# A change to a kernel

A Trainium2 kernel in raw Bass. Each change is traced through the code before it is run; then its result is given, and at the end why.

## The inputs

From the reference program:

~~~python
kernel_name = 'mk_adaln_d1_jaxref_r4_8c4886'
_drawn_inputs = setup_inputs
def setup_inputs(seed: int=0):
    np.random.seed(seed)
    _w = jnp.asarray
    def _L0_attn_setup():
        import jax, jax.numpy as jnp
        import numpy as np
        B, S, D = (4, 512, 256)
        key = jax.random.key(seed)
        k1, k2 = jax.random.split(key)
        x = jax.random.normal(k1, (B, S, D), dtype=jnp.float32)
        W = jax.random.normal(k2, (2 * D, D), dtype=jnp.float32) * 0.02
        return {'x': x, 'W': W}
    _L0_attn_in = _L0_attn_setup()
    def _L0_ffn_setup():
        import jax, jax.numpy as jnp
        import numpy as np
        H = 256
        I = 128
        E = 32
        TOP_K = 6
        N_GROUP = 8
        TOPK_GROUP = 4
        SCALE = 2.5
        N_SHARED = 2
        SI = I * N_SHARED
        B, S = (2, 256)
        key = jax.random.key(seed)
        ks = jax.random.split(key, 8)
        x = jax.random.normal(ks[0], (B, S, H), jnp.float32)
        gate_weight = jax.random.normal(ks[1], (E, H), jnp.float32) * 0.02
        e_score_correction_bias = jax.random.normal(ks[2], (E,), jnp.float32) * 0.01
        experts_gate_up = jax.random.normal(ks[3], (E, 2 * I, H), jnp.float32) * 0.02
        experts_down = jax.random.normal(ks[4], (E, H, I), jnp.float32) * 0.02
        shared_gate_w = jax.random.normal(ks[5], (SI, H), jnp.float32) * 0.02
        shared_up_w = jax.random.normal(ks[6], (SI, H), jnp.float32) * 0.02
        shared_down_w = jax.random.normal(ks[7], (H, SI), jnp.float32) * 0.02
        return {'x': x, 'gate_weight': gate_weight, 'e_score_correction_bias': e_score_correction_bias, 'experts_gate_up': experts_gate_up, 'experts_down': experts_down, 'shared_gate_w': shared_gate_w, 'shared_up_w': shared_up_w, 'shared_down_w': shared_down_w}
    _L0_ffn_in = _L0_ffn_setup()
    _L0_c = _w((lambda *s: np.random.randn(*s).astype(np.float32) * 0.05)(8, 256))
    _L0_wmod = _w((lambda *s: np.random.randn(*s).astype(np.float32) * 0.05)(256, 6 * 256) * 256 ** (-0.5))
    _d = {'L0_attn_x': _L0_attn_in['x'], 'L0_attn_W': _L0_attn_in['W'], 'L0_ffn_gate_weight': _L0_ffn_in['gate_weight'], 'L0_ffn_e_score_correction_bias': _L0_ffn_in['e_score_correction_bias'], 'L0_ffn_experts_gate_up': _L0_ffn_in['experts_gate_up'], 'L0_ffn_experts_down': _L0_ffn_in['experts_down'], 'L0_ffn_shared_gate_w': _L0_ffn_in['shared_gate_w'], 'L0_ffn_shared_up_w': _L0_ffn_in['shared_up_w'], 'L0_ffn_shared_down_w': _L0_ffn_in['shared_down_w'], 'L0_c': _L0_c, 'L0_wmod': _L0_wmod}
    _x0 = _d['L0_attn_x']
    _d['L0_attn_x'] = jax.random.normal(jax.random.fold_in(jax.random.key(seed), 1), (8, 512, 256), dtype=_x0.dtype)
    del _x0
    return _d
def setup_inputs(seed=0):
    import zlib
    import numpy as np
    out = dict(_drawn_inputs(seed))
    spreads = {}
    factors = {'L0_ffn_gate_weight': 8.0,
     'L0_ffn_e_score_correction_bias': 8.0,
     'L0_ffn_experts_gate_up': 8.0,
     'L0_ffn_experts_down': 8.0,
     'L0_ffn_shared_gate_w': 8.0,
     'L0_ffn_shared_up_w': 8.0,
     'L0_ffn_shared_down_w': 8.0}
    for name, (base, spread) in spreads.items():
        noise = np.random.default_rng([zlib.crc32(name.encode()), seed]).standard_normal(out[name].shape)
        drawn = base * np.exp(spread * noise) if base else spread * noise
        out[name] = jnp.asarray(drawn.astype(out[name].dtype))
    for name, factor in factors.items():
        out[name] = (out[name] * factor).astype(out[name].dtype)
    return out
~~~

## The kernel

This version passes the check below. Parts that the changes do not touch are left out, as marked.

~~~python
from contextlib import ExitStack
import concourse.bass as bass
from concourse import mybir
P = 128
ALU = mybir.AluOpType
ACT = mybir.ActivationFunctionType
AX = mybir.AxisListType
F32 = mybir.dt.float32
BF16 = mybir.dt.bfloat16
I32 = mybir.dt.int32
U32 = mybir.dt.uint32
LN_EPS = 1e-5
MIN_GATE = 0.25
MASKED = -1e30
N_GROUP, TOPK_GROUP, TOP_K, ROUTE_SCALE = 8, 4, 6, 2.5
SA, CA, GA, SB, CB, GB = range(6)
# ... lines 17 to 20 left out
def build_adaln_block(nc, x, wT, gateT, bias, guT, dnT, sguT, sdnT, cT, wmod, out):
    B, S, D = x.shape
    E = gateT.shape[1]
    I = dnT.shape[1]
    SI = sdnT.shape[0]
    KD = D // P
    KI = SI // P
    NT = S // P
    T = B * S
    NM = 6 * D
# ... lines 31 to 33 left out
    ROW = D + 3 * TOP_K
    BLOCKS = T * TOP_K // P + E
    NH = -(-BLOCKS // P)
# ... lines 37 to 39 left out
    with ExitStack() as ctx:
        def sb(name, shape, dt=F32):
            return ctx.enter_context(nc.sbuf_tensor(name, shape, dt))
        def sem(name):
            return ctx.enter_context(nc.semaphore(name))
        xs = sb("xs", [P, B * NT, D])
        gu_s = sb("gu_s", [P, KD, E, 2 * I])
        dn_s = sb("dn_s", [P, E, D])
        sgu_s = sb("sgu_s", [P, KD, 2 * SI])
        sdn_s = sb("sdn_s", [P, KI, D])
        gb_all = sb("gb_all", [P, B, D])
        ident = sb("ident", [P, P])
# ... lines 52 to 55 left out
        before = sb("before", [P, N_GROUP, N_GROUP])
        experts_iota = sb("experts_iota", [P, E])
        area = sb("area", [P, E])
        block_no = sb("block_no", [P, NH])
# ... lines 60 to 62 left out
        def early(free, parts=P):
            view = dn_s[:].rearrange("p e d -> p (e d)")[0:parts, taken[0]:taken[0] + free]
# ... lines 65 to 72 stand in the diff
        pT_s = [early(NT * P) for p in (0, 1)]
        gateT_s = sb("gateT_s", [P, KD, E])
        bias_s = sb("bias_s", [P, 1, E])
# ... lines 76 to 82 stand in the diff
        shift = sb("shift", [P, 2 * NT])
        modT = sb("modT", [P, 4, KD, B])
        rs_v, rs_y, rs_a, rs_b = (sb(f"rs_{n}", [P, 2 * NT]) for n in "vyab")
        rs_i = sb("rs_i", [P, 2 * NT], I32)
        h = [sb(f"h{p}", [P, NT, D]) for p in (0, 1)]
        rows = [sb(f"rows{p}", [P, NT, ROW]) for p in (0, 1)]
        hT = sb("hT", [P, KD, S])
        KT = sb("KT", [P, KD, S])
        V = sb("V", [P, NT, D])
        h2T = sb("h2T", [P, KD, S])
# ... lines 93 to 123 left out
        blocks_i = sb("blocks_i", [P, E], I32)
# ... lines 125 to 130 left out
        slot = sb("slot", [P, 1])
        row_f = sb("row_f", [P, 1])
        expert_f = sb("expert_f", [P, 1])
        table_f = sb("table_f", [P, NH + 1])
# ... lines 135 to 143 stand in the diff
        yb = [h[n // NT][:, n % NT, :] for n in range(XG)]
        xgT = [V[:, n, :] for n in (0, 1)]
        sg = [h2T[:, 0, P * n:P * (n + 1)] for n in (0, 1)]
        hs = [h2T[:, 0, P * (n + 2):P * (n + 3)] for n in (0, 1)]
        hsT = [h2T[:, 1, P * n:P * (n + 1)] for n in (0, 1)]
        found = sb("found", [P, XG, 2])
        match = sb("match", [P, 2, 2, TOP_K])
# ... lines 151 to 164 stand in the diff
        experts_loaded = sem("experts_loaded")
        down_loaded = sem("down_loaded")
        c_loaded = sem("c_loaded")
        wmod_first = sem("wmod_first")
# ... lines 169 to 186 stand in the diff
        choose_steps = sem("choose_steps")
        place_steps = sem("place_steps")
        rank_steps = sem("rank_steps")
        share_steps = sem("share_steps")
# ... lines 191 to 198 stand in the diff
        h_turned = sem("h_turned")
# ... lines 200 to 210 left out
        o_scaled = sem("o_scaled")
        x2_ready = sem("x2_ready")
        h2_ready = sem("h2_ready")
        h2_turned = sem("h2_turned")
# ... lines 215 to 257 left out
        def apart(eng):
            eng.sem_inc(waits_apart, 1)
        def run_batches(eng, front, attention):
            front(0, 0, 0)
            attention(0, 0, 0, False, True)
            attention(1, 0, 1, True, True)
            with eng.Fori(1, B // 2 - 1) as m:
                attention(2 * m, m, 0, True, True)
                attention(2 * m + 1, m, 1, True, True)
            attention(B - 2, B // 2 - 1, 0, True, True)
            attention(B - 1, B // 2 - 1, 1, True, False)
# ... lines 269 to 272 left out
        def first_slot(b):
            return 0 if isinstance(b, int) and b == 0 else NT
        def chain(eng, steps, base):
            done = [0]
            def link(ins):
                done[0] += 1
                ins.then_inc(steps, 1)
                eng.wait_ge(steps, base + done[0])
            link.done = done
            return link
# ... lines 283 to 304 left out
        def tile_of(buf, b, i):
            return buf[:, bass.ds(NT * b + i, 1), :].rearrange("p a d -> p (a d)")
# ... lines 307 to 336 left out
        def _(sp):
            pieces = lambda a: a.rearrange("(k p) n -> p k n", p=P)
            sp.dma_start(cT_s[:], pieces(cT)).then_inc(c_loaded, 16)
            sp.dma_start(wmod_s[:, :, 0:2 * D], pieces(wmod)[:, :, 0:2 * D]).then_inc(wmod_first, 16)
            for b in range(2):
                sp.dma_start(xs[:, NT * b:NT * (b + 1), :],
                             x[b].rearrange("(t p) d -> p t d", p=P)).then_inc(x_loaded[b], 16)
            sp.dma_start(wT_s, pieces(wT)).then_inc(w_loaded, 16)
# ... lines 345 to 380 stand in the diff
            sp.wait_ge(table_ready, 1)
            store_table(sp, 0, 0, P)
            store_table(sp, 1, 0, SURE - P)
# ... lines 384 to 390 left out
            def first_rows_of_turn(q):
                _, regs = nc.values_load_multi_w_load_instructions(
                    start_row[0:1, bass.ds(q * XG, XG)], (mybir.EngineType.SP,), min_val=0, max_val=ROWS - P)
# ... lines 394 to 396 left out
                if pads_left:
# ... lines 398 to 400 left out
                    for row in last_rows:
                        sp.dma_start(sorted_dram[bass.ds(row, P), :], pad[:]).then_inc(padded, 16)
            def load_rows(i, q, n, at):
# ... lines 404 to 408 left out
                sp.dma_start(xg[n], sorted_dram[bass.ds(first_row[at], P), :]).then_inc(xg_loaded[n], 16)
# ... lines 410 to 433 left out
        def _(pool):
# ... lines 435 to 451 left out
            g.affine_select(out=causal[:], in_=causal[:], compare_op=ALU.is_ge, fill=MASKED, base=0,
# ... lines 453 to 459 left out
                   ).then_inc(pool_const, 1)
# ... lines 461 to 481 stand in the diff
                        g.indirect_dma_start(
                            out=sorted_dram[:, :], out_offset=bass.IndirectOffsetOnAxis(
                                ap=pos[p][:, t, j:j + 1].bitcast(U32), axis=0),
                            in_=rows[p][:, t, :], in_offset=None).then_inc(scattered[p], 16)
            def add_share(b):
                pool.wait_ge(share_gated, b + 1)
                apart(pool)
                for c in range(NT // 2):
# ... lines 490 to 512 stand in the diff
                apart(pool)
                pool.wait_ge(y_ready, i + 1)
                apart(pool)
                g.indirect_dma_start(
                    out=y_dram[:, :], out_offset=bass.IndirectOffsetOnAxis(ap=dest[n][:, 0:1].bitcast(U32), axis=0),
                    in_=yb[n], in_offset=None, bounds_check=T * TOP_K - 1, oob_is_err=False
                    ).then_inc(y_scattered[n], 16)
                if isinstance(i, int) and i < NT:
# ... lines 521 to 527 left out
            def gate(n, m, k):
# ... lines 529 to 532 left out
            def add_x(n, m, k):
                pool.wait_ge(gated, n + 1)
                apart(pool)
                g.tensor_tensor(tile_of(xs, 0, n), tile_of(xs, 0, n), yg[k], ALU.add).then_inc(out_ready, 1)
            run_tiles(pool, [third, gate, add_x])
        @block.tensor
        def _(pe):
            mm = nc.tensor.matmul
            def turn_h(b, p):
                pe.wait_ge(front_normal, NT * b + NT)
                if isinstance(b, int) and b == 0:
                    turned_to = [bank[1], bank[4]]
                else:
                    turned_to = bank
                if not (isinstance(b, int) and b < 2):
# ... lines 548 to 554 stand in the diff
            def turned_modulation(n):
                for k in range(KD):
                    for kk in range(KD):
                        last = mm(modT_bank[MODT[n] // 2][:, MODT[n] % 2, k, :], wmod_s[:, kk, D * n + P * k:D * n + P * (k + 1)],
                                  silu_c[:, kk, :], start=(kk == 0), stop=(kk == KD - 1))
                return last
# ... lines 561 to 577 stand in the diff
                    turn_h(b, p)
                pe.wait_ge(hT_ready, KD * b + KD)
                if not (isinstance(b, int) and b < 2):
                    pe.wait_ge(rank_read, b - 1)
                for c in range(KD):
                    for k in range(KD):
                        last = mm(bank[2 + c][:], wT_s[:, k, P * c:P * (c + 1)], hT[:, k, :],
                                  start=(k == 0), stop=(k == KD - 1))
                    last.then_inc(kt_mm, 1)
                for t in range(NT):
                    if t % 2 == 0:
                        pe.wait_ge(KT_ready, KD * b + t // 2 + 1)
                    for k in range(KD):
                        last = mm(bank[2 + t // 2][:, D * (t % 2):D * (t % 2 + 1)], hT[:, k, P * t:P * (t + 1)],
# ... lines 592 to 603 stand in the diff
                        if c == 0 and n == 0 and k == 0:
                            pe.wait_ge(esigT_ready, b + 1)
                            apart(pe)
                            for t in range(NT):
                                turned = nc.tensor.transpose(bank[0][:, E * t:E * (t + 1)],
                                                             esigT[:, P * t:P * (t + 1)], ident[0:E, 0:E])
                            turned.then_inc(esig_turned, 1)
# ... lines 611 to 616 stand in the diff
                                  sdn_s[:, c, :], start=(c == 0), stop=(c == KI - 1))
                last.then_inc(share_down, 1)
            def rank_of(b):
# ... lines 620 to 622 left out
                mm(bank[2][:, 0:NT * E], earlier[:], flat, start=True, stop=False, skip_group_check=True)
                for t in range(1, NT):
                    mm(bank[2][:, E * t:E * NT], ones_bf[:], flat[:, 0:E * (NT - t)], start=False, stop=(t == NT - 1),
# ... lines 626 to 636 left out
            def attention(b, m, p, late, more):
# ... lines 638 to 643 left out
                def attend(i):
# ... lines 645 to 647 left out
                    elif i < NT - 1:
                        pe.wait_ge(o_scaled, NT * b + i)
                    for j in range(i + 1):
                        last = mm(attended_in(i)[:, 0:D], pT_s[i % 2][:, P * j:P * (j + 1)], V[:, j, :], start=(j == 0),
                                  stop=(j == i))
                    last.then_inc(attended, 1)
                if not late:
# ... lines 655 to 660 stand in the diff
                    share(b - 1, 0)
# ... lines 662 to 664 left out
                if late:
# ... lines 666 to 669 left out
                if late:
# ... lines 671 to 676 left out
                if more:
                    front(b + 1, None, 1 - p)
# ... lines 679 to 696 stand in the diff
            share(B - 1, 1)
# ... lines 698 to 703 left out
            def load_expert(i, q, n, at):
                pe.reg_load(expert_reg[n], expert_row[0:1, bass.ds(i, 1)])
            def turn_rows(i, q, n, at):
# ... lines 707 to 719 left out
            def turn_hidden(i, q, n, at):
                pe.wait_ge(hs_ready, i + 1)
                nc.tensor.transpose(bank[4 + n % 2][:, 0:P], hs[n % 2], ident[:]).then_inc(hs_turned, 1)
            def down(i, q, n, at):
                e = pe.snap(expert_reg[n], min_val=0, max_val=E - 1)
                pe.wait_ge(hsT_ready, i + 1)
                if not (isinstance(i, int) and i < 2):
                    pe.wait_ge(y_ready, i - 1)
                mm(bank[6 + n % 2][:, 0:D], hsT[n % 2], dn_s[:, bass.ds(e, 1), :].rearrange("p a n -> p (a n)"),
# ... lines 729 to 732 left out
        def _(act):
            a = nc.scalar.activation
# ... lines 735 to 758 stand in the diff
            def front(b, m, p):
                if isinstance(b, int) and b == 0:
                    act.wait_ge(modT_ready, 1)
                for k in range(KD):
                    act.wait_ge(h_turned, KD * b + k + 1)
                    apart(act)
                    turned = [bank[1], bank[4]][k] if isinstance(b, int) and b == 0 else bank[k]
                    modulate(hT[:, k, :], turned[:], b, k, CA, SA).then_inc(hT_ready, 1)
# ... lines 767 to 777 stand in the diff
            def attention(b, m, p, late, more):
                def exps(i):
# ... lines 780 to 783 left out
                    a(probs[i % 2][:, 0:keys], bank[4 + i % 2][:, 0:keys], ACT.Exp, bias=negmax[:, i:i + 1],
                      accum_out=rowsum[:, i:i + 1]).then_inc(probs_ready, 1)
                def copy_turned(i):
# ... lines 787 to 789 left out
                    copy(pT_s[i % 2][:, 0:P * (i + 1)], turned_in(i)[:, 0:P * (i + 1)]).then_inc(pT_ready, 1)
# ... lines 791 to 796 stand in the diff
                if late:
# ... lines 798 to 800 left out
                if more:
# ... lines 802 to 804 left out
                if more:
                    front(b + 1, m + 1 if p == 1 else m, 1 - p)
                else:
                    normal_rows(b, p, m)
                if isinstance(b, int) and b == 0:
                    act.wait_ge(modT_ready, 2)
                for k in range(KD):
                    act.wait_ge(h2_turned, KD * b + k + 1)
                    apart(act)
# ... lines 814 to 821 stand in the diff
                act.wait_ge(xg_turned, i + 1)
                if not (isinstance(i, int) and i < 2):
                    act.wait_ge(gu_mm, i - 1)
                copy(xgT[n % 2], bank[n % 2][:, 0:D]).then_inc(xgT_ready, 1)
            def silu(i, q, n, at):
                act.wait_ge(gu_mm, i + 1)
                if not (isinstance(i, int) and i < 2):
                    act.wait_ge(hs_ready, i - 1)
                a(sg[n % 2], bank[2 + n % 2][:, 0:I], ACT.Silu).then_inc(silu_ready, 1)
            def copy_hidden(i, q, n, at):
# ... lines 832 to 834 left out
                copy(hsT[n % 2], bank[4 + n % 2][:, 0:P]).then_inc(hsT_ready, 1)
            run_blocks(act, [copy_rows, silu, copy_hidden], [0, 1, 2])
            def store(n, m, k):
                act.wait_ge(out_ready, n + 1)
                apart(act)
# ... lines 840 to 842 left out
        def _(dve):
            v = nc.vector
            dve.wait_ge(exp_c_ready, 1)
            link = chain(dve, silu_c_steps, 0)
            link(v.tensor_scalar(sig_c[:], sig_c[:], 1.0, None, ALU.add))
            link(v.reciprocal(sig_c[:], sig_c[:]))
# ... lines 849 to 856 stand in the diff
                for t in range(NT):
                    last = v.bn_stats(st[:, t, :], tile_of(xs, elements[0], t))
                link(last)
                apart(dve)
                if len(elements) > 1:
                    dve.wait_ge(sums_ahead, k + 1)
                    apart(dve)
# ... lines 864 to 870 left out
                for step in range(NEWTON):
                    link(v.tensor_tensor(rs_a[:, 0:n], y, y, ALU.mult))
                    link(v.scalar_tensor_tensor(out=rs_b[:, 0:n], in0=rs_a[:, 0:n], scalar=-0.5, in1=var,
                                                op0=ALU.mult, op1=ALU.mult))
                    link(v.scalar_tensor_tensor(out=y, in0=rs_b[:, 0:n], scalar=1.5, in1=y,
                                                op0=ALU.add, op1=ALU.mult))
                assert link.done[0] == STAT_STEPS, link.done
                v.scalar_tensor_tensor(out=shift[:, 0:n], in0=mv[:, 0:n, 0], scalar=-1.0, in1=y, op0=ALU.mult,
                                       op1=ALU.mult).then_inc(stats_ready, 1)
            def sum_ahead(b):
# ... lines 881 to 931 stand in the diff
                dve.wait_ge(esig_turned, b + 1)
                link(v.tensor_scalar(esig[:].rearrange("p t e -> p (t e)"), bank[0][:, 0:NT * E], 1.0, None, ALU.add))
                link(v.reciprocal(scores[:], esig[:]))
                link(v.tensor_tensor(sfc[:], scores[:], bias_s[:].to_broadcast([P, NT, E]), ALU.add))
# ... lines 936 to 939 left out
                other = gs[:].rearrange("p t (a o) -> p t a o", a=1).to_broadcast(pairs)
                this = gs[:].rearrange("p t (g a) -> p t g a", a=1).to_broadcast(pairs)
# ... lines 942 to 999 left out
            def share(b, c):
# ... lines 1001 to 1007 left out
                v.scalar_tensor_tensor(out=sh[:, c, :], in0=th[:], scalar=0.5, in1=bank[3][:], op0=ALU.mult,
                                       op1=ALU.mult).then_inc(share_hidden, 1)
            def gate_share(b):
                dve.wait_ge(share_down, b + 1)
                gb = tile_of(gb_all, 0, b).rearrange("p (a d) -> p a d", a=1).to_broadcast([P, 2, D])
                halves = [sh[:, c, :].rearrange("p (a d) -> p a d", a=2) for c in range(NT // 2)]
                for c in range(NT // 2):
                    last = v.tensor_tensor(halves[c], bank[c][:].rearrange("p (a d) -> p a d", a=2), gb, ALU.mult)
                last.then_inc(share_gated, 1)
            def attention(b, m, p, late, more):
                def row_max(b, i):
                    dve.wait_ge(scored, NT * b + i + 1)
                    v.tensor_reduce(negmax[:, i:i + 1], bank[4 + i % 2][:, 0:P * (i + 1)], AX.X, ALU.max, negate=True
# ... lines 1021 to 1035 stand in the diff
                    share(b - 1, 0)
                    choose_experts(b - 1, 1 - p, link)
                else:
                    row_max(b, 0)
# ... lines 1040 to 1048 stand in the diff
                row_max(b, 3)
                output(1)
                if late:
                    read_ranks(b - 1)
                if late:
                    gate_share(b - 1)
                output(2)
                if not (isinstance(b, int) and (b == 0 or b >= B - 2)):
                    sum_ahead(b + 2)
                output(3)
                if isinstance(b, int) and b == 0:
                    dve.wait_ge(gb_loaded, 16)
                    apart(dve)
                    dve.wait_ge(x_rest_loaded, 16 * (B - 2))
                    apart(dve)
                    sum_ahead(2)
                dve.wait_ge(x2_ready, NT * b + NT)
                apart(dve)
                dve.wait_ge(front_normal, NT * (b + 2) if more else NT * B)
                apart(dve)
                if late:
                    dve.wait_ge(norm2_normal, NT * b)
                    apart(dve)
                statistics(b + 1, [b] if isinstance(b, int) and b >= B - 2 else [b, b + 2])
# ... lines 1073 to 1091 stand in the diff
                table_link(v.tensor_tensor(rows_of[:], base[:], area[:], ALU.subtract))
                table_link(v.tensor_scalar(blocks_i[:], rows_of[:], float(rounding), None, ALU.add))
# ... lines 1094 to 1150 left out
            def find_dest(i, q, n, at):
                dve.wait_ge(xg_loaded[n], 16 * (q + 1))
                apart(dve)
                v.scalar_tensor_tensor(out=match[:, n % 2],
# ... lines 1155 to 1157 left out
                                       op0=ALU.is_equal, op1=ALU.mult).then_inc(dest_steps, 1)
# ... lines 1159 to 1164 left out
            def hidden(i, q, n, at):
# ... lines 1166 to 1168 left out
                v.tensor_tensor(hs[n % 2], sg[n % 2], bank[2 + n % 2][:, I:2 * I], ALU.mult).then_inc(hs_ready, 1)
# ... lines 1170 to 1203 left out
~~~

## The check

Each version is built for the chip and then run in the instruction-level simulator with its race detector on. The run must end, and the outputs must be finite and agree with the reference within bounds. A version can fail by a data race, a semaphore race, a deadlock, NaN or inf, wrong values, a read of memory that it has not written, or a refusal by the build. The simulator fills memory that was never written with NaN and refuses most reads of bytes that still belong to an earlier tile.

## Change 1, to the kernel above

~~~diff
--- before.py
+++ after.py
@@ -65,8 +65,9 @@
             taken[0] += free
             return view
         wT_s = early(KD * 2 * D).rearrange("p (k n) -> p k n", k=KD)
-        mod = early(NM, B)
-        sign = early(2 * D, B).rearrange("p (j d) -> p j d", j=2)
+        normal_x = early(NT * D).rearrange("p (t d) -> p t d", t=NT)
+        gates = early(2 * D, B)
+        sign = early(2 * D, B)
         t1 = early(D)
         t2 = [early(D) for n in (0, 1)]
         probs = [early(S) for p in (0, 1)]
@@ -76,7 +77,7 @@
         cT_s = sb("cT_s", [P, KD, B])
         silu_c = sb("silu_c", [P, KD, B])
         sig_c = sb("sig_c", [P, KD, B])
-        bc = [sb(f"bc{p}", [P, 5, D]) for p in (0, 1)]
+        ga_all = sb("ga_all", [P, B, D])
         pad = sb("pad", [P, ROW])
         st = sb("st", [P, 2 * NT, 6])
         mv = sb("mv", [P, 2 * NT, 2])
@@ -135,9 +136,9 @@
         table_e = sb("table_e", [P, NH + 1], I32)
         table_r = sb("table_r", [P, NH + 1], I32)
         base_i = sb("base_i", [P, E], I32)
-        expert_row = bc[0][0:1, 0, 0:NH * P].bitcast(I32)
-        start_row = bc[0][0:1, 1, 0:NH * P].bitcast(I32)
-        expert_bc = bc[0][:, 2, 0:NH * P]
+        expert_row = ga_all[0:1, 0, 0:NH * P].bitcast(I32)
+        start_row = ga_all[0:1, 1, 0:NH * P].bitcast(I32)
+        expert_bc = ga_all[:, 2, 0:NH * P]
         hT_row, KT_row = (buf[:].rearrange("p k s -> p (k s)") for buf in (hT, KT))
         xg = [rows[0][:, n, :] for n in range(NT)] + [hT_row[:, ROW * n:ROW * (n + 1)] for n in range(3)] + \
              [KT_row[:, 0:ROW]]
@@ -151,14 +152,14 @@
         dest = [sb(f"place{n}", [P, 1], I32) for n in range(XG)]
         wmod_s = gu_s[:, 0, 0:KD * NM // (2 * I), :].rearrange("p a n -> p (a n)").rearrange(
             "p (k n) -> p k n", k=KD)
-        mod_dram = nc.dram_tensor("mod_dram", [B, NM], F32)
+        gate_dram = nc.dram_tensor("gate_dram", [2, B, D], F32)
         sorted_dram = nc.dram_tensor("sorted_dram", [ROWS, ROW], F32)
         y_dram = nc.dram_tensor("y_dram", [T * TOP_K, D], F32)
         expert_dram = nc.dram_tensor("expert_dram", [NH * P], I32)
         start_dram = nc.dram_tensor("start_dram", [NH * P], I32)
         expert_f_dram = nc.dram_tensor("expert_f_dram", [NH * P], F32)
         bank = [ctx.enter_context(nc.psum_tensor(f"bank{i}", [P, 512], F32)) for i in range(8)]
-        mod_bank = [bank[0], bank[6], bank[7]]
+        gate_bank = bank[7]
         modT_bank = [bank[n][:, 0:2 * KD * B].rearrange("p (j k b) -> p j k b", j=2, k=KD) for n in (3, 5)]
         MODT = {SA: 0, CA: 1, SB: 2, CB: 3}
         w_loaded = sem("w_loaded")
@@ -169,18 +170,18 @@
         wmod_rest = sem("wmod_rest")
         x_loaded = [sem("x_loaded0"), sem("x_loaded1")]
         x_rest_loaded = sem("x_rest_loaded")
-        mod_first_ready = sem("mod_first_ready")
-        bc_first = [sem("bc_first0"), sem("bc_first1")]
-        mod_stored = sem("mod_stored")
-        bc_loaded = [sem("bc_loaded0"), sem("bc_loaded1")]
+        gate_mm = sem("gate_mm")
+        gate_steps = sem("gate_steps")
+        gates_ready = sem("gates_ready")
+        gates_stored = sem("gates_stored")
+        ga_loaded = sem("ga_loaded")
+        h_returned = sem("h_returned")
+        rows_returned = sem("rows_returned")
         gb_loaded = sem("gb_loaded")
         pool_const = sem("pool_const")
         consts_ready = sem("consts_ready")
         exp_c_ready = sem("exp_c_ready")
         silu_c_steps = sem("silu_c_steps")
-        mod_mm = sem("mod_mm")
-        mod_steps = sem("mod_steps")
-        mod_ready = sem("mod_ready")
         sums_ahead = sem("sums_ahead")
         stat_steps = sem("stat_steps")
         attend_steps = sem("attend_steps")
@@ -191,8 +192,6 @@
         modT_mm = sem("modT_mm")
         modT_ready = sem("modT_ready")
         stats_ready = sem("stats_ready")
-        h_scaled = sem("h_scaled")
-        rows_scaled = sem("rows_scaled")
         front_normal = sem("front_normal")
         norm2_normal = sem("norm2_normal")
         h_ready = sem("h_ready")
@@ -345,36 +344,20 @@
             sp.dma_start(wmod_s[:, :, 2 * D:], pieces(wmod)[:, :, 2 * D:]).then_inc(wmod_rest, 16)
             sp.dma_start(gateT_s[:], pieces(gateT)).then_inc(w_loaded, 16)
             sp.dma_start(bias_s[:, 0, :], bias.partition_broadcast(P)).then_inc(w_loaded, 16)
-            sp.wait_ge(mod_first_ready, 1)
-            sp.dma_start(mod_dram[:, 0:2 * D], mod[:, 0:2 * D]).then_inc(mod_stored, 16)
-            sp.wait_ge(mod_stored, 16)
-            for b in range(2):
-                sp.dma_start(bc[b][:, 0:2, :].rearrange("p a d -> p (a d)"),
-                             mod_dram[b, 0:2 * D].partition_broadcast(P)).then_inc(bc_first[b], 16)
-            sp.wait_ge(mod_ready, 1)
-            sp.dma_start(mod_dram[:, 2 * D:], mod[:, 2 * D:]).then_inc(mod_stored, 16)
-            sp.wait_ge(mod_stored, 16 * 2)
-            for b in range(2):
-                sp.dma_start(bc[b][:, 2:, :].rearrange("p a d -> p (a d)"),
-                             mod_dram[b, 2 * D:GB * D].partition_broadcast(P)).then_inc(bc_loaded[b], 16)
+            sp.wait_ge(gates_ready, 1)
+            for j in range(2):
+                sp.dma_start(gate_dram[j], gates[:, D * j:D * (j + 1)]).then_inc(gates_stored, 16)
+            sp.wait_ge(gates_stored, 16 * 2)
+            sp.dma_start(ga_all[:], gate_dram[0].partition_broadcast(P)).then_inc(ga_loaded, 16)
             for b in range(2, B):
                 sp.dma_start(xs[:, NT * b:NT * (b + 1), :],
                              x[b].rearrange("(t p) d -> p t d", p=P)).then_inc(x_rest_loaded, 16)
-            sp.dma_start(gb_all[:], mod_dram[:, GB * D:].partition_broadcast(P)).then_inc(gb_loaded, 16)
+            sp.dma_start(gb_all[:], gate_dram[1].partition_broadcast(P)).then_inc(gb_loaded, 16)
             sp.dma_start(sgu_s[:], sguT.rearrange("(k p) n -> p k n", p=P)).then_inc(experts_loaded, 16)
             sp.dma_start(sdn_s[:], sdnT.rearrange("(k p) n -> p k n", p=P)).then_inc(experts_loaded, 16)
             for k in range(KD):
                 sp.dma_start(gu_s[:, k], guT[:, P * k:P * (k + 1), :].rearrange("e p n -> p e n")
                              ).then_inc(experts_loaded, 16)
-            with sp.Fori(1, B // 2) as m:
-                for p in (0, 1):
-                    sp.wait_ge(h2_ready, 2 * m + p - 1)
-                    apart(sp)
-                    sp.wait_ge(bc_loaded[p], 16 * m)
-                    apart(sp)
-                    sp.dma_start(bc[p][:].rearrange("p a d -> p (a d)"),
-                                 mod_dram[bass.ds(2 * m + p, 1), 0:GB * D].rearrange("a n -> (a n)")
-                                 .partition_broadcast(P)).then_inc(bc_loaded[p], 16)
             sp.wait_ge(o_scaled, NT * B)
             sp.wait_ge(x2_ready, NT * B)
             sp.dma_start(dn_s[:], dnT.rearrange("e p n -> p e n")).then_inc(down_loaded, 16)
@@ -461,21 +444,10 @@
             pool.wait_ge(pool_const, 2)
             g.tensor_copy(base[:], area[:])
             g.tensor_copy(ident_bf[:], ident[:]).then_inc(consts_ready, 1)
-            def all_tiles(vector):
-                return vector.rearrange("p (a d) -> p a d", a=1).to_broadcast([P, NT, D])
-            def shift_h(b, p):
-                pool.wait_ge(h_scaled, b + 1)
-                apart(pool)
-                g.tensor_tensor(h[p][:], h[p][:], all_tiles(bc[p][:, SA, :]), ALU.add).then_inc(h_ready, 1)
-            def shift_rows(b, p):
-                pool.wait_ge(rows_scaled, b + 1)
-                apart(pool)
-                g.tensor_tensor(rows[p][:, :, 0:D], rows[p][:, :, 0:D], all_tiles(bc[p][:, SB, :]), ALU.add
-                                ).then_inc(h2_ready, 1)
             def scatter(b, p, tiles, columns=range(TOP_K)):
                 pool.wait_ge(pos_ready, b + 1)
                 apart(pool)
-                pool.wait_ge(h2_ready, b + 1)
+                pool.wait_ge(h2_ready, 2 * (b + 1))
                 apart(pool)
                 for t in tiles:
                     for j in columns:
@@ -490,23 +462,18 @@
                     two = xs[:, bass.ds(NT * b + 2 * c, 2), :]
                     last = g.tensor_tensor(two, two, sh[:, c, :].rearrange("p (a d) -> p a d", a=2), ALU.add)
                 last.then_inc(share_added, 1)
-            def first_batch(b, m, p):
-                shift_h(b, p)
+            def front(b, m, p):
+                pass
             def attention(b, m, p, late, more):
                 if not (isinstance(b, int) and b < 2):
                     scatter(b - 2, p, LATER)
                 if late:
                     add_share(b - 1)
-                    shift_rows(b - 1, 1 - p)
-                if more:
-                    shift_h(b + 1, 1 - p)
-                if late:
                     scatter(b - 1, 1 - p, SOONER)
             SOONER, LATER = range(NT - 1), range(NT - 1, NT)
-            run_batches(pool, first_batch, attention)
+            run_batches(pool, front, attention)
             scatter(B - 2, B % 2, LATER)
             add_share(B - 1)
-            shift_rows(B - 1, (B - 1) % 2)
             scatter(B - 1, (B - 1) % 2, range(NT // 2))
             def scatter_outputs(i, q, n, at):
                 pool.wait_ge(dest_ready, i + 1)
@@ -548,7 +515,7 @@
                     pe.wait_ge(share_gated, b - 1)
                 for k in range(KD):
                     for t in range(NT):
-                        last = nc.tensor.transpose(turned_to[k][:, P * t:P * (t + 1)], h[p][:, t, P * k:P * (k + 1)],
+                        last = nc.tensor.transpose(turned_to[k][:, P * t:P * (t + 1)], normal_x[:, t, P * k:P * (k + 1)],
                                                    ident[:])
                     last.then_inc(h_turned, 1)
             pe.wait_ge(silu_c_steps, 3)
@@ -561,17 +528,16 @@
             pe.wait_ge(wmod_first, 16)
             turned_modulation(SA)
             turned_modulation(CA).then_inc(modT_mm, 1)
-            for c in range(NM // 512):
-                if c == 1:
-                    pe.wait_ge(consts_ready, 1)
-                    turn_h(0, 0)
-                    pe.wait_ge(wmod_rest, 16)
-                    turned_modulation(SB)
-                    turned_modulation(CB).then_inc(modT_mm, 1)
+            pe.wait_ge(consts_ready, 1)
+            turn_h(0, 0)
+            pe.wait_ge(wmod_rest, 16)
+            for j, n in enumerate((GA, GB)):
                 for k in range(KD):
-                    last = mm(mod_bank[c][0:B, :], silu_c[:, k, :], wmod_s[:, k, 512 * c:512 * (c + 1)],
+                    last = mm(gate_bank[0:B, D * j:D * (j + 1)], silu_c[:, k, :], wmod_s[:, k, D * n:D * (n + 1)],
                               start=(k == 0), stop=(k == KD - 1))
-                last.then_inc(mod_mm, 1)
+            last.then_inc(gate_mm, 1)
+            turned_modulation(SB)
+            turned_modulation(CB).then_inc(modT_mm, 1)
             pe.wait_ge(w_loaded, 16 * 3)
             def front(b, m, p):
                 if not (isinstance(b, int) and b == 0):
@@ -592,12 +558,24 @@
                                   wT_s[:, k, D:2 * D], start=(k == 0), stop=(k == KD - 1))
                     if t % 2 == 1:
                         last.then_inc(v_mm, 1)
+            def back(source, bank_of, tiles):
+                for t in tiles:
+                    for k in range(KD):
+                        at = D * (t % 2) + P * k
+                        last = nc.tensor.transpose(bank_of[:, at:at + P], source[:, k, P * t:P * (t + 1)], ident[:])
+                return last
+            def back_h(b):
+                back(hT, bank[6], range(0, 2)).then_inc(h_returned, 1)
+                back(hT, bank[1], range(2, 4)).then_inc(h_returned, 1)
             def share(b, c):
                 if c == 0:
                     pe.wait_ge(V_ready, 2 * (b + 1) + 2 if not (isinstance(b, int) and b == B - 1) else 2 * B)
                 else:
                     pe.wait_ge(share_hidden, KI * b + c)
                 for n in range(2):
+                    if c == 0 and n == 1:
+                        pe.wait_ge(h2_ready, 2 * b + 1)
+                        back(h2T, bank[1], range(2, 4)).then_inc(rows_returned, 1)
                     for k in range(KD):
                         last = mm(bank[2 + n][:], sgu_s[:, k, SI * n + P * c:SI * n + P * (c + 1)], h2T[:, k, :],
                                   start=(k == 0), stop=(k == KD - 1))
@@ -611,6 +589,7 @@
                 last.then_inc(share_mm, 1)
             def share_out(b):
                 pe.wait_ge(share_hidden, KI * b + KI)
+                pe.wait_ge(h2_ready, 2 * b + 2)
                 for t in range(NT):
                     for c in range(KI):
                         last = mm(bank[t // 2][:, D * (t % 2):D * (t % 2 + 1)], sh[:, c, P * t:P * (t + 1)],
@@ -655,6 +634,8 @@
                     score(b, 0)
                     pe.wait_ge(modT_ready, 2)
                     score(b, 1)
+                    back_h(b)
+                    pe.wait_ge(h_ready, 2)
                 if late:
                     if isinstance(b, int) and b == 1 or not isinstance(b, int) or b:
                         pe.wait_ge(experts_loaded, 16 * (2 + KD))
@@ -679,18 +660,22 @@
                     score(b + 1, 0)
                     pe.wait_ge(o_scaled, NT * (b + 1))
                     score(b + 1, 1)
+                    back_h(b + 1)
                 pe.wait_ge(norm2_normal, NT * b + NT)
                 if late and not more:
                     pe.wait_ge(share_gated, b)
                 for k in range(KD):
+                    if more and k == 1:
+                        pe.wait_ge(h_ready, 2 * (b + 2))
                     for t in range(NT):
-                        last = nc.tensor.transpose(bank[k][:, P * t:P * (t + 1)], rows[p][:, t, P * k:P * (k + 1)],
+                        last = nc.tensor.transpose(bank[k][:, P * t:P * (t + 1)], normal_x[:, t, P * k:P * (k + 1)],
                                                    ident[:])
                     last.then_inc(h2_turned, 1)
                 pe.wait_ge(h2T_ready, KD * b + KD)
                 for k in range(KD):
                     last = mm(bank[7][0:E, :], gateT_s[:, k, :], h2T[:, k, :], start=(k == 0), stop=(k == KD - 1))
                 last.then_inc(logits_mm, 1)
+                back(h2T, bank[1], range(0, 2)).then_inc(rows_returned, 1)
             run_batches(pe, front, attention)
             pe.wait_ge(rank_read, B - 1)
             share(B - 1, 0)
@@ -735,24 +720,36 @@
             copy = nc.scalar.copy
             act.wait_ge(c_loaded, 16)
             a(sig_c[:], cT_s[:], ACT.Exp, scale=-1.0).then_inc(exp_c_ready, 1)
-            def normal(b, slot, out, ready):
+            def normal(b, slot, ready):
                 for t in range(NT):
-                    a(out[:, t, 0:D], tile_of(xs, b, t), ACT.Identity, bias=shift[:, slot + t:slot + t + 1],
+                    a(normal_x[:, t, :], tile_of(xs, b, t), ACT.Identity, bias=shift[:, slot + t:slot + t + 1],
                       scale=rs_y[:, slot + t:slot + t + 1]).then_inc(ready, 1)
             def normal_front(b, p):
                 if not (isinstance(b, int) and b < 2):
                     act.wait_ge(stats_ready, b)
-                    act.wait_ge(o_scaled, NT * (b - 1))
                 else:
                     act.wait_ge(stats_ready, 1)
+                if not (isinstance(b, int) and b < 1):
+                    act.wait_ge(h2_turned if not (isinstance(b, int) and b == 1) else h_turned,
+                                KD * (b - 1) if not (isinstance(b, int) and b == 1) else KD)
                 apart(act)
-                normal(b, first_slot(b), h[p], front_normal)
+                normal(b, first_slot(b), front_normal)
             def normal_rows(b, p, m):
                 act.wait_ge(stats_ready, b + 2)
+                apart(act)
+                normal(b, 0, norm2_normal)
+            def return_h(b, p):
                 if not (isinstance(b, int) and b < 2):
+                    act.wait_ge(o_scaled, NT * (b - 1))
+                for c, n in enumerate((6, 1)):
+                    act.wait_ge(h_returned, 2 * b + c + 1)
+                    copy(h[p][:, 2 * c:2 * c + 2, :].rearrange("p a d -> p (a d)"), bank[n][:]).then_inc(h_ready, 1)
+            def return_rows(b, p, m, c):
+                if c == 0 and not (isinstance(b, int) and b < 2):
                     act.wait_ge(scattered[p], 16 * NT * TOP_K * m)
-                apart(act)
-                normal(b, 0, rows[p], norm2_normal)
+                act.wait_ge(rows_returned, 2 * b + c + 1)
+                copy(rows[p][:, 2 * c:2 * c + 2, 0:D], bank[1][:].rearrange("p (a d) -> p a d", a=2)
+                     ).then_inc(h2_ready, 1)
             def modulate(out, source, b, k, scale, offset):
                 one = lambda n: modT[:, MODT[n], k, bass.ds(b, 1)]
                 return a(out, source, ACT.Identity, bias=one(offset), scale=one(scale))
@@ -767,11 +764,12 @@
                 for c in range(KD):
                     act.wait_ge(kt_mm, KD * b + c + 1)
                     copy(KT[:, c, :], bank[2 + c][:]).then_inc(KT_ready, 1)
-                if not (isinstance(b, int) and b == 0):
-                    normal_rows(b - 1, 1 - p, m if p == 1 else m - 1)
                 for c in range(2):
                     act.wait_ge(v_mm, 2 * b + c + 1)
                     copy(V[:, 2 * c:2 * c + 2, :].rearrange("p a d -> p (a d)"), bank[2 + c][:]).then_inc(V_ready, 1)
+                return_h(b, p)
+                if not (isinstance(b, int) and b == 0):
+                    normal_rows(b - 1, 1 - p, m if p == 1 else m - 1)
             def share(b, c):
                 act.wait_ge(share_mm, KI * b + c + 1)
                 a(th[:], bank[2][:], ACT.Tanh, scale=0.5).then_inc(tanh_ready, 1)
@@ -791,6 +789,7 @@
                 exps(0)
                 exps(1)
                 if late:
+                    return_rows(b - 1, 1 - p, m if p == 1 else m - 1, 1)
                     share(b - 1, 0)
                 copy_turned(0)
                 exps(2)
@@ -814,8 +813,10 @@
                     modulate(h2T[:, k, :], bank[k][:], b, k, CB, SB).then_inc(h2T_ready, 1)
                 act.wait_ge(logits_mm, b + 1)
                 a(esigT, bank[7][0:E, :], ACT.Exp, scale=-1.0).then_inc(esigT_ready, 1)
+                return_rows(b, p, m, 0)
             normal_front(0, 0)
             run_batches(act, front, attention)
+            return_rows(B - 1, (B - 1) % 2, (B - 1) // 2, 1)
             share(B - 1, 0)
             share(B - 1, 1)
             def copy_rows(i, q, n, at):
@@ -849,8 +850,6 @@
             v.tensor_tensor(silu_c[:], sig_c[:], cT_s[:], ALU.mult).then_inc(silu_c_steps, 1)
             dve.wait_ge(consts_ready, 1)
             STAT_STEPS = 5 + 3 * NEWTON
-            def all_tiles(vector):
-                return vector.rearrange("p (a d) -> p a d", a=1).to_broadcast([P, NT, D])
             def statistics(k, elements):
                 n = NT * len(elements)
                 link = chain(dve, stat_steps, STAT_STEPS * k)
@@ -881,51 +880,21 @@
                 for t in range(NT):
                     last = v.bn_stats(st[:, NT + t, :], tile_of(xs, b, t))
                 last.then_inc(sums_ahead, 1)
-            def scale_h(b, m, p):
-                if isinstance(b, int) and b < 2:
-                    dve.wait_ge(bc_first[p], 16)
-                else:
-                    dve.wait_ge(bc_loaded[p], 16 * (m + 1))
-                apart(dve)
-                dve.wait_ge(h_turned, KD * (b + 1))
-                apart(dve)
-                v.tensor_tensor(h[p][:], h[p][:], all_tiles(bc[p][:, CA, :]), ALU.mult).then_inc(h_scaled, 1)
-            def scale_rows(b, p):
-                dve.wait_ge(h2_turned, KD * (b + 1))
-                apart(dve)
-                v.tensor_tensor(rows[p][:, :, 0:D], rows[p][:, :, 0:D], all_tiles(bc[p][:, CB, :]), ALU.mult
-                                ).then_inc(rows_scaled, 1)
             def turned_modulation(half):
                 dve.wait_ge(modT_mm, half + 1)
                 v.tensor_copy(modT[:, 2 * half], modT_bank[half][:, 0])
                 v.tensor_scalar(modT[:, 2 * half + 1], modT_bank[half][:, 1], 1.0, None, ALU.add
                                 ).then_inc(modT_ready, 1)
-            def rest_of_modulation():
-                dve.wait_ge(mod_mm, NM // 512)
-                v.tensor_copy(mod[:, D * GA:D * (SB + 1)], mod_bank[1][0:B, :])
-                v.tensor_scalar(mod[:, D * CB:D * GB], mod_bank[2][0:B, 0:D], 1.0, None, ALU.add)
-                v.tensor_copy(mod[:, D * GB:D * (GB + 1)], mod_bank[2][0:B, D:2 * D]).then_inc(mod_steps, 1)
-                dve.wait_ge(mod_steps, 1)
-                gates = [(sign[:, j, :], mod[:, D * n:D * (n + 1)]) for j, n in enumerate((GA, GB))]
-                for twice, gate in gates:
-                    last = v.tensor_scalar(twice, gate, 0.0, 2.0, ALU.is_ge, ALU.mult)
-                last.then_inc(mod_steps, 1)
-                dve.wait_ge(mod_steps, 2)
-                for twice, gate in gates:
-                    last = v.scalar_tensor_tensor(out=gate, in0=twice, scalar=1.0, in1=gate, op0=ALU.subtract, op1=ALU.mult)
-                last.then_inc(mod_steps, 1)
-                dve.wait_ge(mod_steps, 3)
-                for twice, gate in gates:
-                    last = v.tensor_scalar(gate, gate, MIN_GATE, None, ALU.max)
-                last.then_inc(mod_steps, 1)
-                dve.wait_ge(mod_steps, 4)
-                for twice, gate in gates:
-                    last = v.scalar_tensor_tensor(out=gate, in0=twice, scalar=1.0, in1=gate, op0=ALU.subtract, op1=ALU.mult)
-                last.then_inc(mod_ready, 1)
             def front(b, m, p):
                 turned_modulation(1)
-                rest_of_modulation()
-                scale_h(b, m, p)
+                link = chain(dve, gate_steps, 0)
+                dve.wait_ge(gate_mm, 1)
+                link(v.tensor_scalar(sign, gate_bank[0:B, :], 0.0, 2.0, ALU.is_ge, ALU.mult))
+                link(v.scalar_tensor_tensor(out=gates, in0=sign, scalar=1.0, in1=gate_bank[0:B, :], op0=ALU.subtract,
+                                            op1=ALU.mult))
+                link(v.tensor_scalar(gates, gates, MIN_GATE, None, ALU.max))
+                v.scalar_tensor_tensor(out=gates, in0=sign, scalar=1.0, in1=gates, op0=ALU.subtract, op1=ALU.mult
+                                       ).then_inc(gates_ready, 1)
             CHOOSE = 13
             def choose_groups(b, between=None):
                 link = chain(dve, choose_steps, CHOOSE * b)
@@ -1021,15 +990,15 @@
                                     ).then_inc(max_ready, 1)
                 steps = chain(dve, attend_steps, 2 * NT * b)
                 def output(i):
-                    if i == 0:
-                        dve.wait_ge(h_ready, b + 1)
+                    if i % 2 == 0:
+                        dve.wait_ge(h_ready, 2 * b + i // 2 + 1)
                         apart(dve)
                     dve.wait_ge(attended, NT * b + i + 1)
                     steps(v.reciprocal(rinv[:, i:i + 1], rowsum[:, i:i + 1]))
                     v.scalar_tensor_tensor(out=t1, in0=attended_in(i)[:, 0:D], scalar=rinv[:, i:i + 1], in1=h[p][:, i, :],
                                            op0=ALU.mult, op1=ALU.add).then_inc(o_scaled, 1)
                     dve.wait_ge(o_scaled, NT * b + i + 1)
-                    steps(v.tensor_tensor(t2[i % 2], t1, bc[p][:, GA, :], ALU.mult))
+                    steps(v.tensor_tensor(t2[i % 2], t1, tile_of(ga_all, 0, b), ALU.mult))
                     v.tensor_tensor(tile_of(xs, b, i), tile_of(xs, b, i), t2[i % 2], ALU.add).then_inc(x2_ready, 1)
                 if late:
                     link = choose_groups(b - 1)
@@ -1040,9 +1009,8 @@
                     row_max(b, 1)
                 row_max(b, 2)
                 if isinstance(b, int) and b == 0:
-                    for q in (0, 1):
-                        dve.wait_ge(bc_loaded[q], 16)
-                        apart(dve)
+                    dve.wait_ge(ga_loaded, 16)
+                    apart(dve)
                 output(0)
                 if late:
                     share(b - 1, 1)
@@ -1073,19 +1041,14 @@
                 if more:
                     row_max(b + 1, 0)
                     row_max(b + 1, 1)
-                    scale_h(b + 1, m + 1 if p == 1 else m, 1 - p)
                 if late:
                     place(b - 1, 1 - p)
-                scale_rows(b, p)
             for q in (0, 1):
                 dve.wait_ge(x_loaded[q], 16)
                 apart(dve)
             sum_ahead(1)
             statistics(0, [0, 1])
             turned_modulation(0)
-            dve.wait_ge(mod_mm, 1)
-            v.tensor_copy(mod[:, 0:D], mod_bank[0][0:B, 0:D])
-            v.tensor_scalar(mod[:, D:2 * D], mod_bank[0][0:B, D:2 * D], 1.0, None, ALU.add).then_inc(mod_first_ready, 1)
             run_batches(dve, front, attention)
             table_link = chain(dve, table_steps, 0)
             def blocks_of_experts(rounding, out):
~~~

### Trace

1. Hunks in order.
 - `mod` leaves the early area of `dn_s`. `normal_x` and `gates` enter it.
 - `bc` goes and `ga_all` comes. The routing aliases (`expert_row` and others) move to it.
 - `mod_dram` becomes `gate_dram`, and `gate_bank = bank[7]`.
 - Semaphores: the `mod_*` and `bc_*` ones, `h_scaled` and `rows_scaled` go. `gate_mm`, `gate_steps`, `gates_ready`, `gates_stored`, `ga_loaded`, `h_returned` and `rows_returned` come.
 - SP: gates are stored and broadcast, and the `bc` reload loop goes.
 - Pool: `shift_h` and `shift_rows` go. `scatter` waits for `h2_ready` at 2(b+1).
 - PE: transposes read `normal_x`. Gate matmuls go to bank 7, and `back` turns hT and h2T back into banks 6 and 1.
 - ACT: `normal` writes `normal_x`. `return_h` and `return_rows` fill h and rows.
 - DVE: the scaling goes, a gate chain comes, and `h_ready` counts two per batch.

2. Space. `bc` held 2·5·256·4 = 10240 bytes per partition and `ga_all` holds 8·256·4 = 8192. In the early area, 1536 + 512 words go and 1024 + 512 + 512 come, so its size stays the same. `early` carves the views from `dn_s`, so no allocation grows.

3. Gates. PE writes `gate_bank[0:B, D*j:D*(j+1)]` in two sequential groups in one bank. The Trainium skill (PSUM page) says that the first matmul of a group clears written bits and not data. Group j=0 is complete when j=1 starts, so its data stay. GA and GB are columns from 2D upward, and `pe.wait_ge(wmod_rest, 16)` stands before them. DVE waits `gate_mm` 1, and each dependent step goes through `link`. Each DVE instruction has at most one PSUM tensor input. Operands have 8 partitions by 512 words on both sides, which is legal.

4. Can the `gu_s` load overwrite `wmod_s` while SB and CB matmuls, issued after `gate_mm`, still read it? SP waits `gates_ready`. DVE reaches that after `turned_modulation(1)`, which waits `modT_mm` 2, the increment on the CB matmuls. This closes.

5. Bank 7 next. The first later writer printed is the logits matmul of batch 0, behind `norm2_normal`, hence behind `stats_ready` and DVE's earlier gate chain. Attention's own use of 6 and 7 depends on lines left out (`attended_in`, `turned_in`). Bank 6 in `back_h(0)` has no earlier printed user, and `pe.wait_ge(h_ready, 2)` follows it.

6. Loop counts, batch 0. ACT front(0) modulates from banks 1 and 4, copies KT and V, then `return_h(0)` waits `h_returned` 1 and 2. PE issues `back_h(0)` after score(0,1), which needs `modT_ready` 2 from DVE's front. PE then waits `h_ready` 2, which ACT supplies before `exps(0)`. DVE `output(0)` waits `h_ready` 1 and `output(2)` waits 2. No cycle.

7. Middle trip, b=3 with more. PE front(4), scores and `back_h(4)` raise `h_returned` to 10. ACT `return_h(4)` waits `o_scaled` 12, then 9 and 10, and `h_ready` reaches 10. PE waits `norm2_normal` 16, transposes k=0, and at k=1 waits `h_ready` 2·5 = 10 before writing bank 1. ACT's `normal_rows(3)` comes after `return_h(4)` and needs `stats_ready` 5. `statistics(4)` waits `front_normal` 20, which is `normal_front(4)`. The exact place of that call in ACT's attention is left out, but its `h2_turned` threshold KD·3 = 6 is already met by batches 0 to 2. No cycle shows.

8. Rows. After `logits_mm` PE raises `rows_returned` to 2b+1, and ACT's `return_rows(b,p,m,0)` gives `h2_ready` 2b+1. In the next batch `share(b,0)` at n=1 waits exactly that and turns tiles 2 and 3, giving 2b+2. ACT calls `return_rows(...,1)` before its `share(b-1, 0)`. `share_out` waits 2b+2 before writing bank 1. For the last batch, `return_rows(B - 1, ..., 1)` follows `run_batches`. Counts agree with 2(b+1) in `scatter`.

9. Reuse of `normal_x` within the loop. It is now one buffer serving front and rows.
 - `normal_front(b)` for b≥2 waits `h2_turned` KD(b-1), so all row transposes of batch b-2 are done. For b=1 it waits `h_turned` KD.
 - `normal_rows(b)` follows ACT's front(b+1), which waited `h_turned` KD(b+2), so PE has finished reading the front contents.
 These overwrites are ordered.

10. Reuse of `normal_x` at the end. The view lies inside `dn_s`: `early` takes `dn_s[:].rearrange(...)[..., taken[0]:taken[0] + free]`. SP overwrites all of `dn_s`:
 `sp.wait_ge(o_scaled, NT * B)`
 `sp.wait_ge(x2_ready, NT * B)`
 `sp.dma_start(dn_s[:], dnT...)`.
 With B=8 and NT=4 both thresholds are 32. Is the last use of `normal_x` before that?

11. Take attention(7). DVE's `output(3)` makes the 32nd `x2_ready`. Only then does DVE pass `dve.wait_ge(x2_ready, NT * b + NT)` = 32 and run `statistics(8, [7])`, which produces `stats_ready` 9. ACT's `normal_rows(7)` waits `stats_ready` b+2 = 9, then writes `normal_x` four times. PE waits `norm2_normal` 32 and reads `normal_x[:, t, ...]` eight times. All of this follows the event that frees the SP. Thus the last ACT writes and PE reads come after `x2_ready` 32, and the DMA into the same bytes also comes after `x2_ready` 32.

12. Could another SP wait order it? SP's instructions between the `gu_s` loads and the `dn_s` load are all printed: after the removed Fori come only the two waits. Neither `h2_turned` nor `norm2_normal` is among them. The removed loop's waits were on `h2_ready` up to batch B-2, so they concerned an earlier batch. In the other direction, does ACT or PE wait `down_loaded` before `normal_rows(7)`? `normal_rows` has only `stats_ready` and `apart`. In the old code this phase wrote `rows[p]`, outside `dn_s`, so the two waits covered the early users; `normal_x` breaks that. Even with lucky timing, nothing orders the pair. If the DMA lands first, ACT's writes corrupt down weights; if it lands between, the last batch's rows are wrong.

13. Remaining places. `ga_all` is read by DVE in every output, last before `x2_ready` 32, and its reuse as `expert_row` comes after `table_ready`, much later on DVE. `gates` and `sign` finish before `gates_stored` 32. hT is read by `back_h(b)` before PE turns h(b+1), whose `h_turned` gates ACT's next overwrite.

14. Weighing. The counts and PSUM handovers that can be traced close, and no deadlock shows. The firm fault is `normal_x` inside `dn_s`, used for batch 7's rows with no ordering against the full `dn_s` load. It exists on every schedule, and wrong values would only be its consequence. The forecast is a data race between SP's `dn_s` DMA and ACT's writes or PE's reads of `normal_x`.

Verdict before the run: it fails with a data race (chance of passing: 4 in 100).

### Result

The version failed with a data race.

~~~text
RaceCondition: Single-core race (core 0)
WRITE(dn_s) without proper synchronization with prior op WRITE(dn_s) that updates down_loaded to 16, but this WRITE only waited on down_loaded >= 0. The prior op is SDMA packets on HWDGE queue of SP (qSPDynamicHW) engines 0,1,2,3,4,5,6,7,8,9,10,11,12,13,14,15 (#22 on engine 0).
Prior Instruction I-78 :  SP DMACopy wait:S[x2_ready]>=32 out=[dt.float32@dn_s_set:[[8192, 128], [256, 32], [1, 256]]] in=[dt.float32@dnT_set:[[256, 128], [32768, 32], [1, 256]]] queue=qSPDynamicHW mode=Copy oob_is_err=True cce_op=AluOpType.bypass single_packet=False ant_dge_precooked=True  update:S[down_loaded]+=16
Current Instruction I-4201 : ACT Activation out=[dt.float32@dn_s_set+1024:[[8192, 128], [1, 256]]] in=[dt.float32@xs_set+7168:[[8192, 128], [1, 256]], dt.float32@shift_set:[[8, 128], [1, 1]], dt.float32@rs_y_set:[[8, 128], [1, 1]], 0] func=ActivationFunctionType.Identity  update:S[norm2_normal]++1
~~~

## Trying a fix

Steps 10 to 12 found this fault: I-78, released at x2_ready 32, fills dn_s while I-4201 writes the normal_x view inside it. A repair has to hold SP until h2_turned reaches KD * B, which covers ACT's last writes and PE's last reads.

~~~diff
--- before.py
+++ after.py
@@ -361,4 +361,5 @@
             sp.wait_ge(o_scaled, NT * B)
             sp.wait_ge(x2_ready, NT * B)
+            sp.wait_ge(h2_turned, KD * B)
             sp.dma_start(dn_s[:], dnT.rearrange("e p n -> p e n")).then_inc(down_loaded, 16)
             sp.wait_ge(table_ready, 1)
~~~

The increment of h2_turned to 16 sits on PE's last transposes of normal_x, which follow norm2_normal 32 and so all of ACT's writes. The total is exactly KD * B, and no printed instruction before it waits for down_loaded. The remaining risks are a left-out wait on down_loaded and a fault in the block phase, which the race hid; the ga_all and hT reuse looks ordered. Chance of passing: 86 in 100.

The patched version passed the check.

The run confirms that holding SP's load of `dn_s` until `h2_turned` reaches 16 removes the race; the patched version was not run on a chip. The patch cures the fault and keeps the whole change. It gives up the overlap of the `dn_s` load with batch 7's normalisation and row transposes. The `o_scaled` and `x2_ready` waits before it are now implied by it. The printed code shows no other place to mend. That a repair "has to" wait on `h2_turned` was too strict: a wait on a later event, such as `h2T_ready` at KD * B, would also stand after ACT's last writes and PE's last reads.

## Why change 1 failed

The deciding rule is the Trainium skill's DMA page: a DMA's semaphore waits happen on the issuing sequencer before dispatch, and only its full completion count says that its data has landed. The repair uses the first; the failing version used neither for these accesses. A chip is open to the same fault (not run): ACT's values can replace down weights of experts 4 to 7, or the DMA can spoil the last batch's rows.

The trace in hindsight. Steps 10 to 12 decided it, and the run of the patched version bears them out.

Step 12 has one false count: "The removed loop's waits were on `h2_ready` up to batch B-2". The loop ends at m=3, p=1, so the largest threshold is 2·3+1-1 = 6. With one old increment per batch that covers batches 0 to 5, so the last is B-3. The conclusion that an earlier batch was meant stands.

Step 5 leaves attention's use of banks 6 and 7 to left-out lines. Step 13's ordering of `expert_row` after `table_ready` also rests on lines not printed. The patched version leaves both as they were, and its run reports no fault on either.

To carry over. When a change puts a new buffer into memory that a later DMA reloads, find the buffer's last write and read in the last iteration and check that the DMA's waits come after them. Waits chosen for the former tenants need not cover the new one.
